# Re-pipelining the attention block: low-part splits moved from Vector to GpSimd, PSUM banks shared differently, and the value projection mix moved one step earlier

A Trainium2 kernel in raw Bass, reviewed for correctness before it was run.

## The reference

~~~python
import numpy as np
import jax
import jax.numpy as jnp
def _softmax(x, axis=-1):
    return jax.nn.softmax(x, axis=axis)
def _gelu(x):
    return jax.nn.gelu(x, approximate=True)
def _silu(x):
    return jax.nn.silu(x)
def _sigmoid(x):
    return jax.nn.sigmoid(x)
def _layernorm(x, axis=-1, eps=1e-05):
    m = jnp.mean(x, axis=axis, keepdims=True)
    v = jnp.var(x, axis=axis, keepdims=True)
    return (x - m) / jnp.sqrt(v + eps)
def _scatter_add(tgt, idx, src, axis=0):
    return tgt.at[idx].add(src)
def _segment_sum(src, seg, n):
    return jax.ops.segment_sum(src, seg, n)
kernel_name = 'mk_conv_seq_d1_conv_nhwc512_r2_ec8667'
def setup_inputs(seed: int=0):
    np.random.seed(seed)
    _w = jnp.asarray
    def _rec_inputs():
        import jax
        import jax.numpy as jnp
        _gk = jax.random.key(seed)
        x = -0.000125 + 0.9999 * jax.random.normal(jax.random.fold_in(_gk, 1), (16, 32, 32, 256), jnp.float32)
        return x
    x = _rec_inputs()
    def _L0_conv_setup():
        import jax, jax.numpy as jnp
        import numpy as np
        C = 256
        def _maxpool2x2(x):
            B, H, W, Cc = x.shape
            return x.reshape(B, H // 2, 2, W // 2, 2, Cc).max(axis=(2, 4))
        key = jax.random.key(seed)
        ks = jax.random.split(key, 6)
        x = jax.random.normal(ks[0], (16, 32, 32, C), dtype=jnp.float32)
        s = lambda k, i, o: jax.random.normal(k, (i, o), dtype=jnp.float32) / np.sqrt(i)
        W_theta = s(ks[1], C, C // 8)
        W_phi = s(ks[2], C, C // 8)
        W_g = s(ks[3], C, C // 2)
        W_o = s(ks[4], C // 2, C)
        gamma = jnp.float32(0.7)
        return {'x': x, 'W_theta': W_theta, 'W_phi': W_phi, 'W_g': W_g, 'W_o': W_o, 'gamma': gamma}
    _L0_conv_all = _L0_conv_setup()
    _L0_conv_in = {k: v for k, v in _L0_conv_all.items() if k in ('W_theta', 'W_phi', 'W_g', 'W_o', 'gamma')}
    del _L0_conv_all
    return {'x': x, 'L0_conv_W_theta': _L0_conv_in['W_theta'], 'L0_conv_W_phi': _L0_conv_in['W_phi'], 'L0_conv_W_g': _L0_conv_in['W_g'], 'L0_conv_W_o': _L0_conv_in['W_o'], 'L0_conv_gamma': _L0_conv_in['gamma']}
def reference(x, L0_conv_W_theta, L0_conv_W_phi, L0_conv_W_g, L0_conv_W_o, L0_conv_gamma):
    import jax
    import jax.numpy as jnp
    def _L0_conv_ref(x, W_theta, W_phi, W_g, W_o, gamma):
        import jax, jax.numpy as jnp
        import numpy as np
        C = 256
        def _maxpool2x2(x):
            B, H, W, Cc = x.shape
            return x.reshape(B, H // 2, 2, W // 2, 2, Cc).max(axis=(2, 4))
        B, H, W, Cc = x.shape
        S = H * W
        Sk = S // 4
        theta = jnp.einsum('bhwc,cd->bhwd', x, W_theta)
        phi = _maxpool2x2(jnp.einsum('bhwc,cd->bhwd', x, W_phi))
        g = _maxpool2x2(jnp.einsum('bhwc,cd->bhwd', x, W_g))
        theta = theta.reshape(B, S, Cc // 8)
        phi = phi.reshape(B, Sk, Cc // 8)
        g = g.reshape(B, Sk, Cc // 2)
        beta = jax.nn.softmax(jnp.einsum('bqd,bkd->bqk', theta, phi), axis=-1)
        tmp = jnp.einsum('bqk,bkv->bqv', beta, g).reshape(B, H, W, Cc // 2)
        o = jnp.einsum('bhwv,vc->bhwc', tmp, W_o)
        return gamma * o + x
    def _gn(v, G=32, eps=1e-05):
        B_, H_, W_, C_ = v.shape
        g = v.reshape(B_, H_, W_, G, C_ // G)
        m = jnp.mean(g, axis=(1, 2, 4), keepdims=True)
        s = jnp.var(g, axis=(1, 2, 4), keepdims=True)
        return ((g - m) / jnp.sqrt(s + eps)).reshape(v.shape)
    def _ln_c(v, eps=1e-06):
        m = jnp.mean(v, axis=-1, keepdims=True)
        s = jnp.var(v, axis=-1, keepdims=True)
        return (v - m) / jnp.sqrt(s + eps)
    def _ln_t(v, eps=1e-05):
        m = jnp.mean(v, axis=-1, keepdims=True)
        s = jnp.var(v, axis=-1, keepdims=True)
        return (v - m) / jnp.sqrt(s + eps)
    def _to_tokens(v):
        B_, H_, W_, C_ = v.shape
        return v.reshape(B_, H_ * W_, C_)
    def _from_tokens(t, like):
        return t.reshape(like.shape)
    x = _L0_conv_ref(x, L0_conv_W_theta, L0_conv_W_phi, L0_conv_W_g, L0_conv_W_o, L0_conv_gamma)
    return x
_drawn_inputs = setup_inputs
def setup_inputs(seed=0):
    import zlib
    import numpy as np
    out = dict(_drawn_inputs(seed))
    spreads = {}
    factors = {}
    for name, (base, spread) in spreads.items():
        noise = np.random.default_rng([zlib.crc32(name.encode()), seed]).standard_normal(out[name].shape)
        drawn = base * np.exp(spread * noise) if base else spread * noise
        out[name] = jnp.asarray(drawn.astype(out[name].dtype))
    for name, factor in factors.items():
        out[name] = (out[name] * factor).astype(out[name].dtype)
    return out
~~~

## The kernel before

This version passed the check below.

~~~python
import concourse.bass as bass
from concourse import mybir
from contextlib import ExitStack
B, H, W, C = 16, 32, 32, 256
P = 128
DK = C // 8
DV = C // 2
Q = H * W
NK = Q // 4
WIN = 4
TILES = Q // P
CC = C // P
KC = NK // P
HALF = Q // 2
HT = TILES // 2
SLOTS = 3
TURNS = (B - 3) // SLOTS
THETA = 3 * DK
STACK = THETA + 2
GW = C + 2
class Image:
    def __init__(self, turn, k):
        self.turn, self.k = turn, k
    def at(self, more):
        return Image(self.turn, self.k + more)
    @property
    def number(self):
        return self.turn * SLOTS + self.k
    @property
    def slot(self):
        return self.k % SLOTS
    def is_number(self, n):
        return isinstance(self.turn, int) and self.number == n
    def count(self, per_image, n):
        return self.number * per_image + (n + 1)
    def dma_count(self):
        return (self.turn + (self.k // SLOTS + 1)) * 16
def nonlocal_block(nc, x, w_theta, w_phi, w_g, w_o, gamma, out):
    f32, f32r = mybir.dt.float32, mybir.dt.float32r
    ALU = mybir.AluOpType
    ACT = mybir.ActivationFunctionType
    AX = mybir.AxisListType
    def by_cell(t):
        return t.rearrange("b (j yp dy) (xp dx) c -> b j xp yp dy (dx c)", j=2, dy=2, dx=2)
    x_cells, out_cells = by_cell(x), by_cell(out)
    ctx = ExitStack()
    with ctx:
        def sb(name, shape, dt=f32):
            return ctx.enter_context(nc.sbuf_tensor(name, shape, dt))
        def bank(name):
            return ctx.enter_context(nc.psum_tensor(name, [P, HALF], f32))
        def sem(name):
            return ctx.enter_context(nc.semaphore(name))
        ident = sb("ident", [P, P])
        w_tp = sb("w_tp", [P, CC, P])
        w_tp_hi, w_tp_lo = sb("w_tp_hi", [P, CC, P], f32r), sb("w_tp_lo", [P, CC, P], f32r)
        w_g_sb = sb("w_g_sb", [P, CC, DV])
        w_g_hi, w_g_lo = sb("w_g_hi", [P, CC, DV], f32r), sb("w_g_lo", [P, CC, DV], f32r)
        w_o_sb, w_og = sb("w_o_sb", [P, C]), sb("w_og", [P, C])
        w_o_hi, w_o_lo = sb("w_o_hi", [P, C], f32r), sb("w_o_lo", [P, C], f32r)
        gamma_sb = sb("gamma_sb", [P, 1])
        x_sb = sb("x_sb", [P, SLOTS, TILES, C])
        y_sb = sb("y_sb", [P, TILES, C])
        xT_hi, xT_lo = sb("xT_hi", [P, CC, Q], f32r), sb("xT_lo", [P, CC, Q], f32r)
        theta = sb("theta", [P, SLOTS, Q], f32r)
        phi = sb("phi", [P, SLOTS, NK], f32r)
        phi_max = sb("phi_max", [P, NK])
        phi_hi = sb("phi_hi", [P, NK], f32r)
        g_max = sb("g_max", [P, NK])
        g_hi, g_lo = sb("g_hi", [P, NK], f32r), sb("g_lo", [P, NK], f32r)
        G_hi, G_lo = sb("G_hi", [P, KC, GW], f32r), sb("G_lo", [P, KC, GW], f32r)
        neg_max = sb("neg_max", [P, TILES])
        neg_parts = sb("neg_parts", [P, P])
        neg_rows = sb("neg_rows", [2 * TILES, P], f32r)
        e_sb = sb("e_sb", [P, KC, Q])
        e_hi, e_lo = sb("e_hi", [P, KC, Q], f32r), sb("e_lo", [P, KC, Q], f32r)
        r_sum = sb("r_sum", [P, TILES])
        turn_banks = [bank("turn0"), bank("turn1")]
        proj_banks = [bank("proj0"), bank("proj1")]
        score_banks = [bank("score0"), bank("score1")]
        out_banks = [bank("out0"), bank("out1")]
        G_bank, neg_bank = turn_banks[0], turn_banks[0]
        xT_bank = [turn_banks[1], turn_banks[1], turn_banks[0], turn_banks[1]]
        w_in = sem("w_in")
        const_ready = sem("const_ready")
        const_step = sem("const_step")
        ident_zero, ident_ready = sem("ident_zero"), sem("ident_ready")
        x_in = [[sem(f"x_in{s}{h}") for h in range(2)] for s in range(SLOTS)]
        y_out = [sem(f"y_out{h}") for h in range(2)]
        xT_turned = sem("xT_turned")
        xT_hi_ready, xT_lo_ready = sem("xT_hi_ready"), sem("xT_lo_ready")
        tp_ready, g_ready = sem("tp_ready"), sem("g_ready")
        theta_hi_ready, theta_lo_ready = sem("theta_hi_ready"), sem("theta_lo_ready")
        phi_pooled = sem("phi_pooled")
        phi_copied = sem("phi_copied")
        phi_lo_ready = sem("phi_lo_ready")
        g_pooled = sem("g_pooled")
        g_hi_ready, g_lo_ready = sem("g_hi_ready"), sem("g_lo_ready")
        G_ready = sem("G_ready")
        G_hi_ready, G_lo_ready = sem("G_hi_ready"), sem("G_lo_ready")
        score_ready = sem("score_ready")
        max_ready = sem("max_ready")
        neg_hi_ready, neg_lo_ready = sem("neg_hi_ready"), sem("neg_lo_ready")
        neg_turned = sem("neg_turned")
        neg_rows_ready = sem("neg_rows_ready")
        neg_in = [sem(f"neg_in{s}") for s in range(SLOTS)]
        shifted_ready = sem("shifted_ready")
        e_ready, e_lo_ready = sem("e_ready"), sem("e_lo_ready")
        out_ready = sem("out_ready")
        r_ready = sem("r_ready")
        y_ready = sem("y_ready")
        block = ctx.enter_context(nc.Block())
        def run(eng, step):
            step(Image(0, 0), front=True, back=False, turn=True)
            step(Image(0, 1), front=True, back=True, turn=True)
            with eng.Fori(0, TURNS) as turn:
                for k in range(2, 2 + SLOTS):
                    step(Image(turn, k), front=True, back=True, turn=True)
            for k in range(2 + TURNS * SLOTS, B):
                step(Image(0, k), front=True, back=True, turn=k + 1 < B)
            step(Image(0, B), front=False, back=True, turn=False)
        @block.sync
        def _(sp):
            def load(im, h):
                sp.dma_start(x_sb[:, im.slot, HT * h:HT * (h + 1), :].rearrange("p (dy dx) c -> p dy (dx c)", dy=2),
                             x_cells[im.number, h]).then_inc(x_in[im.slot][h], 16)
            def store(im, h):
                sp.wait_ge(y_ready, im.count(TILES, HT * h + HT - 1))
                sp.dma_start(out_cells[im.number, h],
                             y_sb[:, HT * h:HT * (h + 1), :].rearrange("p (dy dx) c -> p dy (dx c)", dy=2),
                             ).then_inc(y_out[h], 16)
            load(Image(0, 0), 0)
            load(Image(0, 0), 1)
            for n in range(3):
                sp.dma_start(w_tp[:, :, DK * n:DK * (n + 1)],
                             w_theta.rearrange("(a p) n -> p a n", p=P)).then_inc(w_in, 16)
            sp.dma_start(w_tp[:, :, THETA:P], w_phi.rearrange("(a p) n -> p a n", p=P)).then_inc(w_in, 16)
            sp.dma_start(w_g_sb[:, :, :], w_g.rearrange("(a p) n -> p a n", p=P)).then_inc(w_in, 16)
            sp.dma_start(w_o_sb[:, :], w_o).then_inc(w_in, 16)
            sp.dma_start(gamma_sb[:, :], gamma.partition_broadcast(P)).then_inc(w_in, 16)
            for n in range(1, SLOTS):
                load(Image(0, n), 0)
                load(Image(0, n), 1)
            def step(im, front, back, turn):
                if back:
                    for h in range(2):
                        store(im.at(-1), h)
                        if not any(im.at(SLOTS - 1).is_number(n) for n in (B, B + 1, B + 2)):
                            load(im.at(SLOTS - 1), h)
            run(sp, step)
            for h in range(2):
                sp.wait_ge(y_out[h], 16 * B)
        @block.tensor
        def _(pe):
            def turn_x(im, f):
                h, c = divmod(f, CC)
                pe.wait_ge(x_in[im.slot][h], im.dma_count())
                if f == 0:
                    if not im.is_number(0):
                        pe.wait_ge(xT_lo_ready, im.at(-1).count(4, 3))
                elif f == 2:
                    if not im.is_number(0):
                        pe.wait_ge(neg_rows_ready, im.at(-1).count(1, 0))
                else:
                    pe.wait_ge(xT_lo_ready, im.count(4, 0 if f == 1 else 1))
                for t in range(HT):
                    last = nc.tensor.transpose(xT_bank[f][:, P * t:P * (t + 1)],
                                               x_sb[:, im.slot, HT * h + t, P * c:P * (c + 1)], ident[:, :])
                last.then_inc(xT_turned, 1)
            def project(im, hi, lo, h, bank, done):
                n = 0
                for c in range(CC):
                    for w, xT in ((hi, xT_hi), (lo, xT_hi), (hi, xT_lo)):
                        last = nc.tensor.matmul(bank[:, :], w[:, c, :], xT[:, c, HALF * h:HALF * (h + 1)],
                                                start=(n == 0), stop=(n == 3 * CC - 1))
                        n += 1
                last.then_inc(done, 1)
            def theta_phi(im, h):
                pe.wait_ge(xT_lo_ready, im.count(4, CC * h + CC - 1))
                if not im.is_number(0):
                    pe.wait_ge(g_pooled, im.at(-1).count(2, h))
                project(im, w_tp_hi, w_tp_lo, h, proj_banks[h], tp_ready)
            def values(im, h):
                pe.wait_ge(theta_lo_ready, im.count(2, h))
                project(im, w_g_hi, w_g_lo, h, proj_banks[h], g_ready)
            def score(im, n):
                if n == 0:
                    pe.wait_ge(theta_lo_ready, im.count(2, 1))
                    pe.wait_ge(phi_lo_ready, im.count(1, 0))
                if n >= 2:
                    pe.wait_ge(max_ready, im.count(4, n - 2))
                elif not im.is_number(0):
                    pe.wait_ge(e_ready, im.at(-1).count(4, n + 2))
                for i in range(2):
                    t = 2 * n + i
                    last = nc.tensor.matmul(score_banks[n % 2][:, NK * i:NK * (i + 1)],
                                            theta[0:THETA, im.slot, P * t:P * (t + 1)],
                                            phi[0:THETA, im.slot, :], start=(i == 0), stop=True,
                                            skip_group_check=True)
                last.then_inc(score_ready, 1)
            def turn_max(im):
                pe.wait_ge(neg_lo_ready, im.count(1, 0))
                if not im.is_number(0):
                    pe.wait_ge(G_lo_ready, im.at(-1).count(1, 0))
                nc.tensor.transpose(neg_bank[:, 0:P], neg_parts[:, :], ident[:, :]).then_inc(neg_turned, 1)
            def shifted(im, n):
                h, k = divmod(n, KC)
                if n == 0:
                    pe.wait_ge(neg_in[im.slot], im.dma_count())
                if n < 2:
                    pe.wait_ge(max_ready, im.count(4, n + 2))
                else:
                    pe.wait_ge(e_ready, im.count(4, n - 2))
                nc.tensor.matmul(score_banks[n % 2][:, :], phi[0:STACK, im.slot, P * k:P * (k + 1)],
                                 theta[0:STACK, im.slot, HALF * h:HALF * (h + 1)],
                                 start=True, stop=True).then_inc(shifted_ready, 1)
            def mix(im):
                pe.wait_ge(g_hi_ready, im.count(1, 0))
                pe.wait_ge(g_lo_ready, im.count(1, 0))
                pe.wait_ge(xT_lo_ready, mix_frees(im))
                n = 0
                for k in range(KC):
                    cells = slice(P * k, P * (k + 1))
                    for g, w in ((g_hi, w_o_hi), (g_hi, w_o_lo), (g_lo, w_o_hi)):
                        last = nc.tensor.matmul(G_bank[:, C * k:C * (k + 1)], g[:, cells], w[:, :],
                                                start=(n == 0), stop=(n % 3 == 2), skip_group_check=True)
                        n += 1
                last.then_inc(G_ready, 1)
            def mix_frees(im):
                last = im.is_number(B - 1)
                return im.count(4, 3) if last else im.at(1).count(4, 2)
            def output(im, t):
                if t == 0:
                    pe.wait_ge(G_lo_ready, im.count(1, 0))
                if t % HT == 0:
                    pe.wait_ge(e_lo_ready, im.count(4, KC * (t // HT) + KC - 1))
                if not (im.is_number(0) and t < 2):
                    pe.wait_ge(y_ready, im.count(TILES, t - 2))
                n = 0
                for k in range(KC):
                    pixels = slice(P * t, P * (t + 1))
                    for e, G in ((e_hi, G_hi), (e_hi, G_lo), (e_lo, G_hi)):
                        last = nc.tensor.matmul(out_banks[t % 2][:, 0:GW], e[:, k, pixels], G[:, k, :],
                                                start=(n == 0), stop=(n == 3 * KC - 1))
                        n += 1
                last.then_inc(out_ready, 1)
            pe.wait_ge(ident_ready, 1)
            for f in range(4):
                turn_x(Image(0, 0), f)
            pe.wait_ge(const_ready, 1)
            def step(im, front, back, turn):
                old = im.at(-1)
                if back:
                    shifted(old, 0)
                if front:
                    theta_phi(im, 0)
                if back:
                    shifted(old, 1)
                if front:
                    theta_phi(im, 1)
                if back:
                    mix(old)
                    shifted(old, 2)
                if front:
                    values(im, 0)
                if back:
                    shifted(old, 3)
                if front:
                    values(im, 1)
                for t in range(TILES):
                    if front and t < 4:
                        score(im, t)
                    if turn and t == 4:
                        turn_x(im.at(1), 0)
                    if back:
                        output(old, t)
                    if front and t == 4:
                        turn_max(im)
                    if turn and t >= 4 and t < 7:
                        turn_x(im.at(1), t - 3)
            run(pe, step)
        @block.scalar
        def _(act):
            def x_hi(im, f):
                h, c = divmod(f, CC)
                act.wait_ge(xT_turned, im.count(4, f))
                if not im.is_number(0):
                    act.wait_ge(g_ready, im.at(-1).count(2, h))
                nc.scalar.copy(xT_hi[:, c, HALF * h:HALF * (h + 1)], xT_bank[f][:, :]).then_inc(xT_hi_ready, 1)
            def theta_hi(im, h):
                act.wait_ge(tp_ready, im.count(2, h))
                nc.scalar.copy(theta[0:THETA, im.slot, HALF * h:HALF * (h + 1)],
                               proj_banks[h][0:THETA, :]).then_inc(theta_hi_ready, 1)
            def phi_parts(im):
                act.wait_ge(phi_pooled, im.count(2, 1))
                if not im.is_number(0):
                    act.wait_ge(phi_lo_ready, im.at(-1).count(1, 0))
                pooled = phi_max[2 * DK:THETA, :]
                for dst in (phi_hi[2 * DK:THETA, :], phi[0:DK, im.slot, :], phi[DK:2 * DK, im.slot, :]):
                    nc.scalar.copy(dst, pooled).then_inc(phi_copied, 1)
            def exponentials(im, n):
                h, k = divmod(n, KC)
                pixels = slice(HALF * h, HALF * (h + 1))
                act.wait_ge(shifted_ready, im.count(4, n))
                if not im.is_number(0):
                    act.wait_ge(out_ready, im.at(-1).count(TILES, HT * h + HT - 1))
                    act.wait_ge(e_lo_ready, im.at(-1).count(4, n))
                nc.scalar.activation(e_hi[:, k, pixels], score_banks[n % 2][:, :], ACT.Exp)
                nc.scalar.activation(e_sb[:, k, pixels], score_banks[n % 2][:, :], ACT.Exp).then_inc(e_ready, 1)
            def G_high(im):
                act.wait_ge(G_ready, im.count(1, 0))
                if not im.is_number(0):
                    act.wait_ge(out_ready, im.at(-1).count(TILES, TILES - 1))
                nc.scalar.copy(G_hi[:, :, 0:C], G_bank[:, :].rearrange("p (k c) -> p k c", k=KC)).then_inc(G_hi_ready, 1)
            def g_high(im):
                act.wait_ge(g_pooled, im.count(2, 1))
                if not im.is_number(0):
                    act.wait_ge(G_ready, im.at(-1).count(1, 0))
                nc.scalar.copy(g_hi[:, :], g_max[:, :]).then_inc(g_hi_ready, 1)
            def max_rows(im):
                act.wait_ge(neg_turned, im.count(1, 0))
                if not im.is_number(0):
                    act.wait_ge(neg_in[(im.k - 1) % SLOTS], im.at(-1).dma_count())
                nc.scalar.copy(neg_rows[:, :], neg_bank[0:2 * TILES, 0:P]).then_inc(neg_rows_ready, 1)
            def max_into_stack(im):
                act.wait_ge(neg_rows_ready, im.count(1, 0))
                act.dma_start(theta[THETA:STACK, im.slot, :].bitcast(f32).rearrange("r (t n) -> r t n", t=TILES),
                              neg_rows[:, :].bitcast(f32)).then_inc(neg_in[im.slot], 16)
            for f in range(4):
                x_hi(Image(0, 0), f)
            def step(im, front, back, turn):
                old = im.at(-1)
                if back:
                    exponentials(old, 0)
                if front:
                    theta_hi(im, 0)
                if back:
                    exponentials(old, 1)
                if front:
                    theta_hi(im, 1)
                    phi_parts(im)
                if back:
                    G_high(old)
                    exponentials(old, 2)
                    exponentials(old, 3)
                if front:
                    g_high(im)
                if turn:
                    x_hi(im.at(1), 0)
                if front:
                    max_rows(im)
                if turn:
                    x_hi(im.at(1), 1)
                if front:
                    max_into_stack(im)
                if turn:
                    x_hi(im.at(1), 2)
                    x_hi(im.at(1), 3)
            run(act, step)
        @block.gpsimd
        def _(pool):
            nc.gpsimd.memset(ident[:, :], 0.0).then_inc(ident_zero, 1)
            pool.wait_ge(ident_zero, 1)
            nc.gpsimd.affine_select(out=ident[:, :], in_=ident[:, :], compare_op=ALU.not_equal, fill=1.0,
                                    base=0, pattern=[[-1, P]], channel_multiplier=1).then_inc(ident_ready, 1)
            def e_low(im, n):
                h, k = divmod(n, KC)
                pixels = slice(HALF * h, HALF * (h + 1))
                pool.wait_ge(e_ready, im.count(4, n))
                if not im.is_number(0):
                    pool.wait_ge(out_ready, im.at(-1).count(TILES, HT * h + HT - 1))
                nc.gpsimd.tensor_tensor(e_lo[:, k, pixels], e_sb[:, k, pixels], e_hi[:, k, pixels].bitcast(f32),
                                        ALU.subtract).then_inc(e_lo_ready, 1)
            def g_low(im):
                pool.wait_ge(g_hi_ready, im.count(1, 0))
                if not im.is_number(0):
                    pool.wait_ge(G_ready, im.at(-1).count(1, 0))
                nc.gpsimd.tensor_tensor(g_lo[:, :], g_max[:, :], g_hi[:, :].bitcast(f32),
                                        ALU.subtract).then_inc(g_lo_ready, 1)
            def step(im, front, back, turn):
                if back:
                    for n in range(4):
                        e_low(im.at(-1), n)
                if front:
                    g_low(im)
            run(pool, step)
        @block.vector
        def _(dve):
            v = nc.vector
            def x_lo(im, f):
                h, c = divmod(f, CC)
                pixels = slice(HALF * h, HALF * (h + 1))
                dve.wait_ge(xT_hi_ready, im.count(4, f))
                v.tensor_tensor(xT_lo[:, c, pixels], xT_bank[f][:, :], xT_hi[:, c, pixels].bitcast(f32),
                                ALU.subtract).then_inc(xT_lo_ready, 1)
            def phi_pool(im, h):
                dve.wait_ge(tp_ready, im.count(2, h))
                if h == 0 and not im.is_number(0):
                    dve.wait_ge(phi_lo_ready, im.at(-1).count(1, 0))
                v.tensor_reduce(phi_max[2 * DK:THETA, P * h:P * (h + 1)],
                                proj_banks[h][THETA:P, :].rearrange("p (w n) -> p n w", w=WIN),
                                AX.X, ALU.max).then_inc(phi_pooled, 1)
            def theta_lo(im, h):
                rows, pixels = slice(DK, 2 * DK), slice(HALF * h, HALF * (h + 1))
                dve.wait_ge(theta_hi_ready, im.count(2, h))
                v.tensor_tensor(theta[rows, im.slot, pixels], proj_banks[h][rows, :],
                                theta[rows, im.slot, pixels].bitcast(f32), ALU.subtract).then_inc(theta_lo_ready, 1)
            def phi_lo(im):
                rows = slice(2 * DK, THETA)
                dve.wait_ge(phi_copied, im.count(3, 2))
                v.tensor_tensor(phi[rows, im.slot, :], phi_max[rows, :], phi_hi[rows, :].bitcast(f32),
                                ALU.subtract).then_inc(phi_lo_ready, 1)
            def G_low(im):
                dve.wait_ge(G_hi_ready, im.count(1, 0))
                v.tensor_tensor(G_lo[:, :, 0:C], G_bank[:, :].rearrange("p (k c) -> p k c", k=KC),
                                G_hi[:, :, 0:C].bitcast(f32), ALU.subtract).then_inc(G_lo_ready, 1)
            def g_pool(im, h):
                dve.wait_ge(g_ready, im.count(2, h))
                if h == 0 and not im.is_number(0):
                    dve.wait_ge(g_lo_ready, im.at(-1).count(1, 0))
                v.tensor_reduce(g_max[:, P * h:P * (h + 1)], proj_banks[h][:, :].rearrange("p (w n) -> p n w", w=WIN),
                                AX.X, ALU.max).then_inc(g_pooled, 1)
            def maxima(im, n):
                dve.wait_ge(score_ready, im.count(4, n))
                v.tensor_reduce(neg_max[:, 2 * n:2 * n + 2],
                                score_banks[n % 2][:, :].rearrange("p (t k) -> p t k", t=2),
                                AX.X, ALU.max, negate=True).then_inc(max_ready, 1)
            def max_parts(im):
                dve.wait_ge(max_ready, im.count(4, 3))
                if not im.is_number(0):
                    dve.wait_ge(neg_turned, im.at(-1).count(1, 0))
                v.tensor_copy(neg_parts[:, 0:TILES].bitcast(f32r), neg_max[:, :]).then_inc(neg_hi_ready, 1)
                dve.wait_ge(neg_hi_ready, im.count(1, 0))
                v.tensor_tensor(neg_parts[:, TILES:2 * TILES], neg_max[:, :], neg_parts[:, 0:TILES],
                                ALU.subtract).then_inc(neg_lo_ready, 1)
            def reciprocal(im, t):
                dve.wait_ge(out_ready, im.count(TILES, t))
                v.reciprocal(r_sum[:, t:t + 1], out_banks[t % 2][:, C:C + 1]).then_inc(r_ready, 1)
            def finish(im, t):
                dve.wait_ge(r_ready, im.count(TILES, t))
                if t % HT == 0 and not im.is_number(0):
                    dve.wait_ge(y_out[t // HT], im.number * 16)
                v.scalar_tensor_tensor(y_sb[:, t, :], out_banks[t % 2][:, 0:C], r_sum[:, t:t + 1],
                                       x_sb[:, im.slot, t, :], ALU.mult, ALU.add).then_inc(y_ready, 1)
            v.memset(neg_parts[:, :], 0.0).then_inc(const_step, 1)
            v.memset(phi[THETA:STACK, :, :].bitcast(f32), 1.0).then_inc(const_step, 1)
            v.memset(G_hi[:, :, C:GW].bitcast(f32), 1.0).then_inc(const_step, 1)
            v.memset(G_lo[:, :, C:GW].bitcast(f32), 0.0).then_inc(const_step, 1)
            dve.wait_ge(w_in, 7 * 16)
            v.tensor_copy(w_tp_hi[:, :, :], w_tp[:, :, :]).then_inc(const_step, 1)
            v.tensor_copy(w_g_hi[:, :, :], w_g_sb[:, :, :]).then_inc(const_step, 1)
            v.tensor_scalar(w_og[:, :], w_o_sb[:, :], gamma_sb[:, 0:1], None, ALU.mult).then_inc(const_step, 1)
            dve.wait_ge(const_step, 7)
            v.tensor_copy(w_o_hi[:, :], w_og[:, :]).then_inc(const_step, 1)
            v.tensor_tensor(w_tp_lo[:, :, :], w_tp[:, :, :], w_tp_hi[:, :, :].bitcast(f32), ALU.subtract)
            v.tensor_tensor(w_g_lo[:, :, :], w_g_sb[:, :, :], w_g_hi[:, :, :].bitcast(f32), ALU.subtract)
            dve.wait_ge(const_step, 8)
            v.tensor_tensor(w_o_lo[:, :], w_og[:, :], w_o_hi[:, :].bitcast(f32), ALU.subtract).then_inc(const_ready, 1)
            for f in range(4):
                x_lo(Image(0, 0), f)
            def step(im, front, back, turn):
                old = im.at(-1)
                if front:
                    for h in range(2):
                        phi_pool(im, h)
                        theta_lo(im, h)
                    phi_lo(im)
                if back:
                    G_low(old)
                if front:
                    g_pool(im, 0)
                    g_pool(im, 1)
                for t in range(TILES + 1):
                    if front and t < 4:
                        maxima(im, t)
                    if front and t == 4:
                        max_parts(im)
                    if turn and 5 <= t:
                        x_lo(im.at(1), t - 5)
                    if back and t > 0:
                        finish(old, t - 1)
                    if back and t < TILES:
                        reciprocal(old, t)
            run(dve, step)
_INS = ["x", "L0_conv_W_theta", "L0_conv_W_phi", "L0_conv_W_g", "L0_conv_W_o", "L0_conv_gamma"]
def kernel(**inputs):
    import numpy as _np
    import concourse.bacc as _bacc
    from concourse import mybir as _mybir
    from concourse.bass_utils import run_bass_kernel_spmd as _run
    nc = _bacc.Bacc("TRN2", target_bir_lowering=False, num_devices=1)
    arrays, args = {}, []
    for name in _INS:
        a = _np.atleast_1d(_np.ascontiguousarray(inputs[name]))
        arrays[f"in_{name}"] = a
        args.append(nc.dram_tensor(f"in_{name}", a.shape, _mybir.dt.from_np(a.dtype), kind="ExternalInput").ap())
    out = nc.dram_tensor("out", (B, H, W, C), _mybir.dt.float32, kind="ExternalOutput").ap()
    nonlocal_block(nc, *args, out)
    r = _run(nc, [arrays], core_ids=[0])
    return r.results[0]["out"]
~~~

## The change

The rewrite takes the low-part subtractions for transposed x and for G off the Vector engine. ScalarE now evacuates each PSUM bank twice, once rounded to f32r and once as plain fp32 in `xT` or `G_sb`, and GpSimd subtracts the two in SBUF. The turn banks then serve only the x transposes, while the row-max transpose and the mix borrow the two score banks between the scores and the shifted scores. `mix` runs at the end of its own image's front step, with `G_hi` and `G_lo` held in three slots, so that the next step can begin its projections at once.

~~~diff
--- before.py
+++ after.py
@@ -60,16 +60,18 @@
         w_o_hi, w_o_lo = sb("w_o_hi", [P, C], f32r), sb("w_o_lo", [P, C], f32r)
         gamma_sb = sb("gamma_sb", [P, 1])
         x_sb = sb("x_sb", [P, SLOTS, TILES, C])
         y_sb = sb("y_sb", [P, TILES, C])
+        xT = sb("xT", [P, CC, Q])
         xT_hi, xT_lo = sb("xT_hi", [P, CC, Q], f32r), sb("xT_lo", [P, CC, Q], f32r)
         theta = sb("theta", [P, SLOTS, Q], f32r)
         phi = sb("phi", [P, SLOTS, NK], f32r)
         phi_max = sb("phi_max", [P, NK])
         phi_hi = sb("phi_hi", [P, NK], f32r)
         g_max = sb("g_max", [P, NK])
         g_hi, g_lo = sb("g_hi", [P, NK], f32r), sb("g_lo", [P, NK], f32r)
-        G_hi, G_lo = sb("G_hi", [P, KC, GW], f32r), sb("G_lo", [P, KC, GW], f32r)
+        G_sb = sb("G_sb", [P, KC * C])
+        G_hi, G_lo = sb("G_hi", [P, SLOTS, KC, GW], f32r), sb("G_lo", [P, SLOTS, KC, GW], f32r)
         neg_max = sb("neg_max", [P, TILES])
         neg_parts = sb("neg_parts", [P, P])
         neg_rows = sb("neg_rows", [2 * TILES, P], f32r)
         e_sb = sb("e_sb", [P, KC, Q])
@@ -78,27 +80,26 @@
         turn_banks = [bank("turn0"), bank("turn1")]
         proj_banks = [bank("proj0"), bank("proj1")]
         score_banks = [bank("score0"), bank("score1")]
         out_banks = [bank("out0"), bank("out1")]
-        G_bank, neg_bank = turn_banks[0], turn_banks[0]
-        xT_bank = [turn_banks[1], turn_banks[1], turn_banks[0], turn_banks[1]]
+        neg_bank, G_bank = score_banks
         w_in = sem("w_in")
         const_ready = sem("const_ready")
         const_step = sem("const_step")
         ident_zero, ident_ready = sem("ident_zero"), sem("ident_ready")
         x_in = [[sem(f"x_in{s}{h}") for h in range(2)] for s in range(SLOTS)]
         y_out = [sem(f"y_out{h}") for h in range(2)]
         xT_turned = sem("xT_turned")
-        xT_hi_ready, xT_lo_ready = sem("xT_hi_ready"), sem("xT_lo_ready")
+        xT_copied, xT_lo_ready = sem("xT_copied"), sem("xT_lo_ready")
         tp_ready, g_ready = sem("tp_ready"), sem("g_ready")
         theta_hi_ready, theta_lo_ready = sem("theta_hi_ready"), sem("theta_lo_ready")
         phi_pooled = sem("phi_pooled")
         phi_copied = sem("phi_copied")
         phi_lo_ready = sem("phi_lo_ready")
         g_pooled = sem("g_pooled")
         g_hi_ready, g_lo_ready = sem("g_hi_ready"), sem("g_lo_ready")
         G_ready = sem("G_ready")
-        G_hi_ready, G_lo_ready = sem("G_hi_ready"), sem("G_lo_ready")
+        G_copied, G_lo_ready = sem("G_copied"), sem("G_lo_ready")
         score_ready = sem("score_ready")
         max_ready = sem("max_ready")
         neg_hi_ready, neg_lo_ready = sem("neg_hi_ready"), sem("neg_lo_ready")
         neg_turned = sem("neg_turned")
@@ -154,18 +155,14 @@
         def _(pe):
             def turn_x(im, f):
                 h, c = divmod(f, CC)
                 pe.wait_ge(x_in[im.slot][h], im.dma_count())
-                if f == 0:
-                    if not im.is_number(0):
-                        pe.wait_ge(xT_lo_ready, im.at(-1).count(4, 3))
-                elif f == 2:
-                    if not im.is_number(0):
-                        pe.wait_ge(neg_rows_ready, im.at(-1).count(1, 0))
-                else:
-                    pe.wait_ge(xT_lo_ready, im.count(4, 0 if f == 1 else 1))
+                if f >= 2:
+                    pe.wait_ge(xT_copied, im.count(4, f - 2))
+                elif not im.is_number(0):
+                    pe.wait_ge(xT_copied, im.at(-1).count(4, f + 2))
                 for t in range(HT):
-                    last = nc.tensor.transpose(xT_bank[f][:, P * t:P * (t + 1)],
+                    last = nc.tensor.transpose(turn_banks[f % 2][:, P * t:P * (t + 1)],
                                                x_sb[:, im.slot, HT * h + t, P * c:P * (c + 1)], ident[:, :])
                 last.then_inc(xT_turned, 1)
             def project(im, hi, lo, h, bank, done):
                 n = 0
@@ -199,37 +196,34 @@
                                             skip_group_check=True)
                 last.then_inc(score_ready, 1)
             def turn_max(im):
                 pe.wait_ge(neg_lo_ready, im.count(1, 0))
-                if not im.is_number(0):
-                    pe.wait_ge(G_lo_ready, im.at(-1).count(1, 0))
+                pe.wait_ge(max_ready, im.count(4, 2))
                 nc.tensor.transpose(neg_bank[:, 0:P], neg_parts[:, :], ident[:, :]).then_inc(neg_turned, 1)
             def shifted(im, n):
                 h, k = divmod(n, KC)
                 if n == 0:
+                    pe.wait_ge(neg_rows_ready, im.count(1, 0))
                     pe.wait_ge(neg_in[im.slot], im.dma_count())
-                if n < 2:
-                    pe.wait_ge(max_ready, im.count(4, n + 2))
+                elif n == 1:
+                    pe.wait_ge(G_copied, im.count(1, 0))
                 else:
                     pe.wait_ge(e_ready, im.count(4, n - 2))
                 nc.tensor.matmul(score_banks[n % 2][:, :], phi[0:STACK, im.slot, P * k:P * (k + 1)],
                                  theta[0:STACK, im.slot, HALF * h:HALF * (h + 1)],
                                  start=True, stop=True).then_inc(shifted_ready, 1)
             def mix(im):
                 pe.wait_ge(g_hi_ready, im.count(1, 0))
                 pe.wait_ge(g_lo_ready, im.count(1, 0))
-                pe.wait_ge(xT_lo_ready, mix_frees(im))
+                pe.wait_ge(max_ready, im.count(4, 3))
                 n = 0
                 for k in range(KC):
                     cells = slice(P * k, P * (k + 1))
                     for g, w in ((g_hi, w_o_hi), (g_hi, w_o_lo), (g_lo, w_o_hi)):
                         last = nc.tensor.matmul(G_bank[:, C * k:C * (k + 1)], g[:, cells], w[:, :],
                                                 start=(n == 0), stop=(n % 3 == 2), skip_group_check=True)
                         n += 1
                 last.then_inc(G_ready, 1)
-            def mix_frees(im):
-                last = im.is_number(B - 1)
-                return im.count(4, 3) if last else im.at(1).count(4, 2)
             def output(im, t):
                 if t == 0:
                     pe.wait_ge(G_lo_ready, im.count(1, 0))
                 if t % HT == 0:
@@ -239,9 +233,9 @@
                 n = 0
                 for k in range(KC):
                     pixels = slice(P * t, P * (t + 1))
                     for e, G in ((e_hi, G_hi), (e_hi, G_lo), (e_lo, G_hi)):
-                        last = nc.tensor.matmul(out_banks[t % 2][:, 0:GW], e[:, k, pixels], G[:, k, :],
+                        last = nc.tensor.matmul(out_banks[t % 2][:, 0:GW], e[:, k, pixels], G[:, im.slot, k, :],
                                                 start=(n == 0), stop=(n == 3 * KC - 1))
                         n += 1
                 last.then_inc(out_ready, 1)
             pe.wait_ge(ident_ready, 1)
@@ -249,45 +243,46 @@
                 turn_x(Image(0, 0), f)
             pe.wait_ge(const_ready, 1)
             def step(im, front, back, turn):
                 old = im.at(-1)
-                if back:
-                    shifted(old, 0)
-                if front:
-                    theta_phi(im, 0)
-                if back:
-                    shifted(old, 1)
-                if front:
-                    theta_phi(im, 1)
-                if back:
-                    mix(old)
-                    shifted(old, 2)
+                for n in range(2):
+                    if front:
+                        theta_phi(im, n)
+                    if back:
+                        shifted(old, n)
                 if front:
                     values(im, 0)
                 if back:
+                    shifted(old, 2)
                     shifted(old, 3)
                 if front:
                     values(im, 1)
                 for t in range(TILES):
                     if front and t < 4:
                         score(im, t)
-                    if turn and t == 4:
+                    if turn and t == 1:
                         turn_x(im.at(1), 0)
+                    if front and t == 5:
+                        turn_max(im)
+                    if turn and t == 5:
+                        turn_x(im.at(1), 3)
+                    if front and t == 7:
+                        mix(im)
                     if back:
                         output(old, t)
-                    if front and t == 4:
-                        turn_max(im)
-                    if turn and t >= 4 and t < 7:
-                        turn_x(im.at(1), t - 3)
+                    if turn and t in (2, 3):
+                        turn_x(im.at(1), t - 1)
             run(pe, step)
         @block.scalar
         def _(act):
-            def x_hi(im, f):
+            def x_copies(im, f):
                 h, c = divmod(f, CC)
                 act.wait_ge(xT_turned, im.count(4, f))
                 if not im.is_number(0):
                     act.wait_ge(g_ready, im.at(-1).count(2, h))
-                nc.scalar.copy(xT_hi[:, c, HALF * h:HALF * (h + 1)], xT_bank[f][:, :]).then_inc(xT_hi_ready, 1)
+                    act.wait_ge(xT_lo_ready, im.at(-1).count(4, f))
+                nc.scalar.copy(xT_hi[:, c, HALF * h:HALF * (h + 1)], turn_banks[f % 2][:, :])
+                nc.scalar.copy(xT[:, c, HALF * h:HALF * (h + 1)], turn_banks[f % 2][:, :]).then_inc(xT_copied, 1)
             def theta_hi(im, h):
                 act.wait_ge(tp_ready, im.count(2, h))
                 nc.scalar.copy(theta[0:THETA, im.slot, HALF * h:HALF * (h + 1)],
                                proj_banks[h][0:THETA, :]).then_inc(theta_hi_ready, 1)
@@ -306,13 +301,14 @@
                     act.wait_ge(out_ready, im.at(-1).count(TILES, HT * h + HT - 1))
                     act.wait_ge(e_lo_ready, im.at(-1).count(4, n))
                 nc.scalar.activation(e_hi[:, k, pixels], score_banks[n % 2][:, :], ACT.Exp)
                 nc.scalar.activation(e_sb[:, k, pixels], score_banks[n % 2][:, :], ACT.Exp).then_inc(e_ready, 1)
-            def G_high(im):
+            def G_copies(im):
                 act.wait_ge(G_ready, im.count(1, 0))
                 if not im.is_number(0):
-                    act.wait_ge(out_ready, im.at(-1).count(TILES, TILES - 1))
-                nc.scalar.copy(G_hi[:, :, 0:C], G_bank[:, :].rearrange("p (k c) -> p k c", k=KC)).then_inc(G_hi_ready, 1)
+                    act.wait_ge(G_lo_ready, im.at(-1).count(1, 0))
+                nc.scalar.copy(G_hi[:, im.slot, :, 0:C], G_bank[:, :].rearrange("p (k c) -> p k c", k=KC))
+                nc.scalar.copy(G_sb[:, :], G_bank[:, :]).then_inc(G_copied, 1)
             def g_high(im):
                 act.wait_ge(g_pooled, im.count(2, 1))
                 if not im.is_number(0):
                     act.wait_ge(G_ready, im.at(-1).count(1, 0))
@@ -321,42 +317,36 @@
                 act.wait_ge(neg_turned, im.count(1, 0))
                 if not im.is_number(0):
                     act.wait_ge(neg_in[(im.k - 1) % SLOTS], im.at(-1).dma_count())
                 nc.scalar.copy(neg_rows[:, :], neg_bank[0:2 * TILES, 0:P]).then_inc(neg_rows_ready, 1)
-            def max_into_stack(im):
                 act.wait_ge(neg_rows_ready, im.count(1, 0))
                 act.dma_start(theta[THETA:STACK, im.slot, :].bitcast(f32).rearrange("r (t n) -> r t n", t=TILES),
                               neg_rows[:, :].bitcast(f32)).then_inc(neg_in[im.slot], 16)
             for f in range(4):
-                x_hi(Image(0, 0), f)
+                x_copies(Image(0, 0), f)
             def step(im, front, back, turn):
                 old = im.at(-1)
-                if back:
-                    exponentials(old, 0)
-                if front:
-                    theta_hi(im, 0)
-                if back:
-                    exponentials(old, 1)
-                if front:
-                    theta_hi(im, 1)
+                for n in range(2):
+                    if front:
+                        theta_hi(im, n)
+                    if back:
+                        exponentials(old, n)
+                if front:
                     phi_parts(im)
                 if back:
-                    G_high(old)
                     exponentials(old, 2)
                     exponentials(old, 3)
                 if front:
                     g_high(im)
                 if turn:
-                    x_hi(im.at(1), 0)
+                    for f in range(3):
+                        x_copies(im.at(1), f)
                 if front:
                     max_rows(im)
                 if turn:
-                    x_hi(im.at(1), 1)
-                if front:
-                    max_into_stack(im)
-                if turn:
-                    x_hi(im.at(1), 2)
-                    x_hi(im.at(1), 3)
+                    x_copies(im.at(1), 3)
+                if front:
+                    G_copies(im)
             run(act, step)
         @block.gpsimd
         def _(pool):
             nc.gpsimd.memset(ident[:, :], 0.0).then_inc(ident_zero, 1)
@@ -370,8 +360,22 @@
                 if not im.is_number(0):
                     pool.wait_ge(out_ready, im.at(-1).count(TILES, HT * h + HT - 1))
                 nc.gpsimd.tensor_tensor(e_lo[:, k, pixels], e_sb[:, k, pixels], e_hi[:, k, pixels].bitcast(f32),
                                         ALU.subtract).then_inc(e_lo_ready, 1)
+            def x_low(im, f):
+                h, c = divmod(f, CC)
+                pixels = slice(HALF * h, HALF * (h + 1))
+                pool.wait_ge(xT_copied, im.count(4, f))
+                if not im.is_number(0):
+                    pool.wait_ge(g_ready, im.at(-1).count(2, h))
+                nc.gpsimd.tensor_tensor(xT_lo[:, c, pixels], xT[:, c, pixels], xT_hi[:, c, pixels].bitcast(f32),
+                                        ALU.subtract).then_inc(xT_lo_ready, 1)
+            def G_low(im):
+                pool.wait_ge(G_copied, im.count(1, 0))
+                nc.gpsimd.tensor_tensor(G_lo[:, im.slot, :, 0:C], G_sb[:, :].rearrange("p (k c) -> p k c", k=KC),
+                                        G_hi[:, im.slot, :, 0:C].bitcast(f32), ALU.subtract).then_inc(G_lo_ready, 1)
+            for f in range(4):
+                x_low(Image(0, 0), f)
             def g_low(im):
                 pool.wait_ge(g_hi_ready, im.count(1, 0))
                 if not im.is_number(0):
                     pool.wait_ge(G_ready, im.at(-1).count(1, 0))
@@ -382,18 +386,17 @@
                     for n in range(4):
                         e_low(im.at(-1), n)
                 if front:
                     g_low(im)
+                if turn:
+                    for f in range(4):
+                        x_low(im.at(1), f)
+                if front:
+                    G_low(im)
             run(pool, step)
         @block.vector
         def _(dve):
             v = nc.vector
-            def x_lo(im, f):
-                h, c = divmod(f, CC)
-                pixels = slice(HALF * h, HALF * (h + 1))
-                dve.wait_ge(xT_hi_ready, im.count(4, f))
-                v.tensor_tensor(xT_lo[:, c, pixels], xT_bank[f][:, :], xT_hi[:, c, pixels].bitcast(f32),
-                                ALU.subtract).then_inc(xT_lo_ready, 1)
             def phi_pool(im, h):
                 dve.wait_ge(tp_ready, im.count(2, h))
                 if h == 0 and not im.is_number(0):
                     dve.wait_ge(phi_lo_ready, im.at(-1).count(1, 0))
@@ -409,12 +412,8 @@
                 rows = slice(2 * DK, THETA)
                 dve.wait_ge(phi_copied, im.count(3, 2))
                 v.tensor_tensor(phi[rows, im.slot, :], phi_max[rows, :], phi_hi[rows, :].bitcast(f32),
                                 ALU.subtract).then_inc(phi_lo_ready, 1)
-            def G_low(im):
-                dve.wait_ge(G_hi_ready, im.count(1, 0))
-                v.tensor_tensor(G_lo[:, :, 0:C], G_bank[:, :].rearrange("p (k c) -> p k c", k=KC),
-                                G_hi[:, :, 0:C].bitcast(f32), ALU.subtract).then_inc(G_lo_ready, 1)
             def g_pool(im, h):
                 dve.wait_ge(g_ready, im.count(2, h))
                 if h == 0 and not im.is_number(0):
                     dve.wait_ge(g_lo_ready, im.at(-1).count(1, 0))
@@ -424,13 +423,14 @@
                 dve.wait_ge(score_ready, im.count(4, n))
                 v.tensor_reduce(neg_max[:, 2 * n:2 * n + 2],
                                 score_banks[n % 2][:, :].rearrange("p (t k) -> p t k", t=2),
                                 AX.X, ALU.max, negate=True).then_inc(max_ready, 1)
-            def max_parts(im):
+            def max_hi(im):
                 dve.wait_ge(max_ready, im.count(4, 3))
                 if not im.is_number(0):
                     dve.wait_ge(neg_turned, im.at(-1).count(1, 0))
                 v.tensor_copy(neg_parts[:, 0:TILES].bitcast(f32r), neg_max[:, :]).then_inc(neg_hi_ready, 1)
+            def max_lo(im):
                 dve.wait_ge(neg_hi_ready, im.count(1, 0))
                 v.tensor_tensor(neg_parts[:, TILES:2 * TILES], neg_max[:, :], neg_parts[:, 0:TILES],
                                 ALU.subtract).then_inc(neg_lo_ready, 1)
             def reciprocal(im, t):
@@ -443,10 +443,10 @@
                 v.scalar_tensor_tensor(y_sb[:, t, :], out_banks[t % 2][:, 0:C], r_sum[:, t:t + 1],
                                        x_sb[:, im.slot, t, :], ALU.mult, ALU.add).then_inc(y_ready, 1)
             v.memset(neg_parts[:, :], 0.0).then_inc(const_step, 1)
             v.memset(phi[THETA:STACK, :, :].bitcast(f32), 1.0).then_inc(const_step, 1)
-            v.memset(G_hi[:, :, C:GW].bitcast(f32), 1.0).then_inc(const_step, 1)
-            v.memset(G_lo[:, :, C:GW].bitcast(f32), 0.0).then_inc(const_step, 1)
+            v.memset(G_hi[:, :, :, C:GW].bitcast(f32), 1.0).then_inc(const_step, 1)
+            v.memset(G_lo[:, :, :, C:GW].bitcast(f32), 0.0).then_inc(const_step, 1)
             dve.wait_ge(w_in, 7 * 16)
             v.tensor_copy(w_tp_hi[:, :, :], w_tp[:, :, :]).then_inc(const_step, 1)
             v.tensor_copy(w_g_hi[:, :, :], w_g_sb[:, :, :]).then_inc(const_step, 1)
             v.tensor_scalar(w_og[:, :], w_o_sb[:, :], gamma_sb[:, 0:1], None, ALU.mult).then_inc(const_step, 1)
@@ -455,33 +455,29 @@
             v.tensor_tensor(w_tp_lo[:, :, :], w_tp[:, :, :], w_tp_hi[:, :, :].bitcast(f32), ALU.subtract)
             v.tensor_tensor(w_g_lo[:, :, :], w_g_sb[:, :, :], w_g_hi[:, :, :].bitcast(f32), ALU.subtract)
             dve.wait_ge(const_step, 8)
             v.tensor_tensor(w_o_lo[:, :], w_og[:, :], w_o_hi[:, :].bitcast(f32), ALU.subtract).then_inc(const_ready, 1)
-            for f in range(4):
-                x_lo(Image(0, 0), f)
             def step(im, front, back, turn):
                 old = im.at(-1)
                 if front:
                     for h in range(2):
                         phi_pool(im, h)
                         theta_lo(im, h)
                     phi_lo(im)
-                if back:
-                    G_low(old)
                 if front:
                     g_pool(im, 0)
                     g_pool(im, 1)
                 for t in range(TILES + 1):
                     if front and t < 4:
                         maxima(im, t)
-                    if front and t == 4:
-                        max_parts(im)
-                    if turn and 5 <= t:
-                        x_lo(im.at(1), t - 5)
                     if back and t > 0:
                         finish(old, t - 1)
+                    if front and t == 3:
+                        max_hi(im)
                     if back and t < TILES:
                         reciprocal(old, t)
+                    if front and t == 3:
+                        max_lo(im)
             run(dve, step)
 _INS = ["x", "L0_conv_W_theta", "L0_conv_W_phi", "L0_conv_W_g", "L0_conv_W_o", "L0_conv_gamma"]
 def kernel(**inputs):
     import numpy as _np
~~~

## The check

The check is the build for the chip, then a run in the instruction-level simulator with its race detector on. The run must end, and the outputs must be finite and agree with the reference within bounds. The ways it can end:

A. it passes
B. a data race: two accesses to the same memory (SBUF, PSUM or DRAM) that nothing orders, a PSUM bank conflict among them
C. a semaphore race: a wait that different increments can meet, or an increment or clear that is not ordered with a wait and can change what the wait sees
D. deadlock or hang: instructions wait on each other for ever, whether the build finds the cycle, the simulator stops, or the run times out
E. NaN or inf turns up in an output or on the way
F. wrong values: finite, but they differ from the reference by more than the check allows
G. a read of memory that was never written or still holds another tile's data, or an access out of bounds
H. the build refuses the kernel: no space, an operand or instruction that the hardware rules do not allow, or a check of the builder such as low-precision accumulation
I. the chip stops the program with an error

## The review, before the run

Each engine runs the same sequence: image 0, image 1, four turns of three images (2 to 13), images 14 and 15, then a back-only step 16.

**Score banks (most risk).** `neg_bank, G_bank = score_banks` puts five users per image on each bank.
- Bank 0, in PE order: `score(im,0)`, `score(im,2)`, `turn_max(im)`, `shifted(im,0)`, `shifted(im,2)`, `score(im+1,0)`. The guards are `max_ready` count(4,0), `max_ready` count(4,2), `neg_rows_ready`, `e_ready` count(4,0) and `e_ready` count(4,2). Each is the last reader of the previous contents.
- Bank 1: `score(im,1)`, `score(im,3)`, `mix(im)`, `shifted(im,1)`, `shifted(im,3)`. The guards are `max_ready` count(4,1), `max_ready` count(4,3), `G_copied` and `e_ready` count(4,1). The next `score(im+1,1)` waits for `e_ready` count(4,3).
- `G_copied` is attached to the second of two ScalarE copies, so it covers both reads. The exponentials already used this pattern.
- Written bits: only `n == 0` of `mix` has `start`. Columns 256 to 511 are clear at their first matmul and are overwritten.

**Turn banks.** `turn_x` f=2,3 waits for `xT_copied` of f-2. f=0,1 waits for the previous image's f+2. ScalarE is the only reader left.

**xT, xT_hi, xT_lo.** ScalarE rewrites `xT_hi` after `g_ready` (the last matmul reader) and after `xT_lo_ready` count(4,f) (the GpSimd reader). The second wait also covers `xT`. GpSimd rewrites `xT_lo` after `g_ready`. `theta_phi(im,h)` waits for 4·im+2h+2, which is exactly f=2h and 2h+1.

**G_sb, G_hi, G_lo.** `G_sb` is rewritten after `G_lo_ready` of the previous image. A G slot is reused by image im+3. That image's `mix` follows `output(im,7)` in PE order, and `G_copies` waits for `G_ready`, so the old reads are ordered. The 1.0 and 0.0 columns are set for all three slots under `const_step`, whose count is still 7 and then 8.

**g_max, g_hi, g_lo.** `G_ready(im-1)` and `g_lo_ready(im-1)` guard the rewrites; `mix(im-1)` waits for both halves first.

**neg_parts, neg_rows, theta rows 96:98.** `max_hi` waits for `neg_turned(im-1)`, and `max_lo` waits for `neg_hi_ready`. `max_rows` waits for the previous image's DMA, copies, waits for its own `neg_rows_ready`, then issues the DMA. Each `neg_in` semaphore has one DMA in flight.

**Deadlock.**
- PE issues `turn_x` 0, 1, 2, `turn_max`, `turn_x` 3, `mix`. ScalarE consumes `x_copies` 0, 1, 2, `max_rows`, `x_copies` 3, `G_copies`: the same order.
- `turn_max` at t=5 needs `max_lo`, which Vector runs after `reciprocal(old,3)`. That needs `output(old,3)`, issued at t=3.
- `output(old,4)` needs `finish(old,2)`, which precedes `max_hi` on Vector.
- `turn_x` 2 needs `x_copies` 0, hence `g_high`, hence `g_pool(im,1)`, which precedes every `maxima`.
- `mix(im)` needs `g_low(im)`, behind `e_low(old,3)`. That needs only exponentials issued before the scores.
- The GpSimd prologue `x_low(Image(0,0), f)` comes after `ident_ready` is issued and depends on no later GpSimd work.
- Step 15 runs `mix`, `G_copies` and `G_low` without a turn. Step 16 has only back work.

**Bank conflicts.** `theta_hi` and `phi_pool` still read one projection bank at once, but in partitions 0:96 and 96:128, which are separate quadrants. No new pair of engines shares a bank at one time.

**Space and operands.** SBUF comes to about 129 KiB per partition, under the roughly 208 KiB the Trainium skill's SBUF page gives as usable. GpSimd's new operands are all in SBUF; that matters because the skill's PSUM page bars GpSimd from PSUM. An f32r output from a GpSimd subtract already existed in `e_low`.

**Numerics.** The subtraction uses an fp32 copy of the same PSUM values, so the split is unchanged.

**Least trust.** The borrowed score banks, where the `turn_max`/`shifted(im,0)` and `mix`/`shifted(im,1)` handovers cross a step boundary. Both are closed by the waits above.

Chances: A 88%, B 5%, C 1%, D 2%, E 0.5%, F 1%, G 0.5%, H 1.5%, I 0.5%.

Forecast: A

## The result

The version passed the check.

## Why

The check ran the build and the simulator with the race detector, and the version passed, as the version before did. No variant with a wait removed was run, so which wait carries weight comes from reading.

**Score bank 1.** `mix(im)` fills it at the end of its step. `shifted(im,1)` overwrites it in the next, after `pe.wait_ge(G_copied, im.count(1, 0))`. `G_copied` rises on the second of two ScalarE copies, so both reads are behind it. The old wait, `max_ready` count(4,3), would have let the matmul through before the copies. Moving `then_inc(G_copied, 1)` to the `G_hi` copy would leave the `G_sb` read open (not run).

**Score bank 0.** `turn_max` writes it, `max_rows` reads it, and `shifted(im,0)` overwrites it. `neg_rows_ready` orders this directly. The `neg_in` wait also implies it, because ScalarE issues that DMA only after waiting for `neg_rows_ready`.

**Turn banks.** ScalarE is the only reader left. `turn_x` waits for `xT_copied` of the tile two places earlier, and that count rises on the second copy.

**G slots.** The old `G_high` waited for the previous image's last output. `G_copies` dropped that wait. In PE order `mix(im)` precedes `output(old,7)`, so `G_ready` can arrive while that output still reads the old G. The index `im.slot` separates the two. With a single slot and these waits, the copy would race with `output(old,7)` (not run). By the order of the code, G of at most two images is live at once; `im.slot` counts three, as a turn of the loop holds three images, so the index stays static.

**Covers that are doubled.** Several waits state what a chain already gives:
- `xT_lo_ready` in `x_copies` follows from `g_ready`, because `values` comes after `theta_phi`, which waited for that tile's low part.
- `G_lo_ready` in `G_copies` follows from `G_ready`, because `mix(im)` comes after `output(old,0)`.
- `max_ready` in `mix` follows from `turn_max`, earlier on PE, which waited for `neg_lo_ready`.

The `g_ready` wait in `x_copies` is doubled too: `g_high` of the previous image, earlier on ScalarE, waited for both counts of `g_pooled`, and Vector raises those after `g_ready`.

**Progress.** PE issues `turn_x` 0, 1, 2, `turn_max`, `turn_x` 3, `mix`. ScalarE consumes them in the same order and ends with `G_copies`. `G_copies(im)` could not keep its old place in the next step. There it would stand after `exponentials(old, 1)` on ScalarE. PE would wait at `shifted(old,1)` for `G_copied`, while ScalarE waited at `exponentials(old, 1)` for that matmul. That is a deadlock (not run).

**Setup counts.** The memsets cover all three G slots in one instruction each, so `const_step` still reaches 7 and then 8.

**Numbers.** `xT` and `G_sb` are fp32 copies of the PSUM values from which the rounded high parts come, so the subtraction on GpSimd forms the same difference. Only the first matmul of `mix` carries `start`. It clears the bank's bits, so the second column half is overwritten at its first matmul and no scores remain in the sum.

**Not settled.** The result does not show whether the new schedule is faster, how close the output is to the bound, or whether any doubled wait could be dropped.

## On a chip

No run on a chip is shown. The VectorE page of the Trainium skill reports stale same-engine reads on silicon when no semaphore stands between two Vector instructions. The new `max_hi` and `max_lo` keep such a wait in `neg_hi_ready`, but whether the first of two ScalarE copies has fully landed when only the second one increments rests on the code's pattern and on nothing measured above.

## The review in hindsight

The forecast was right. The deciding step was listing the users of each score bank in PE order and matching every handover to its last reader, then comparing the issue order of PE with the consuming order of ScalarE. The dropped output wait in the G copy was also closed correctly, through the slot index and `mix(im)` following the older outputs on PE.

There is one numeric flaw. The review gives SBUF as "about 129 KiB per partition". Adding up the declared shapes gives 128,676 bytes, which is about 126 KiB. The margin to the limit makes this harmless.

The review also presents waits such as `xT_lo_ready` in `x_copies` as the guard. By the code they restate an order that earlier waits already give; for `xT_lo_ready` and `g_ready` in `x_copies`, the wait of `g_high` earlier on ScalarE gives it. The guards it names do hold, and the conclusion stands; it leaves unsaid which of them are doubled.

## What to carry to other kernels

When a change lends a PSUM bank to further users, list every user of the bank in the writer's program order and name the wait that covers the last reader before each overwrite. If that reader is now two instructions, check that the increment sits on the second. When a wait on the readers of an old value is dropped, look for the buffer index that replaces it and count how many images can be live. When a producer moves to another step, walk the issue order of one engine against the consuming order of the other, because a wait left on the wrong side of the move can close a cycle.
